# A change to a kernel

A Trainium2 kernel in raw Bass. Each change is traced through the code before it is run; then its result is given, and at the end why.

## The inputs

From the reference program:

~~~python
kernel_name = 'mk_decoder_preln_d1_seqx_r8_e9bd60'
~~~

The reference program's inputs, by name, type and shape:

~~~text
x: float32 [16, 56, 512]
ctx_4096: float32 [16, 1500, 512]
L0_attn_wq: float32 [512, 512]
L0_attn_wk: float32 [512, 128]
L0_attn_wv: float32 [512, 128]
L0_attn_wo: float32 [512, 512]
L0_xattn_Wq_d: float32 [512, 64]
L0_xattn_W_qk: float32 [64, 512]
L0_xattn_Wkv_d: float32 [512, 32]
L0_xattn_Wv_u: float32 [32, 512]
L0_ffn_gate: float32 [8, 16]
L0_ffn_kernel: float32 [512, 512]
L0_ffn_bias: float32 [512]
L0_ffn_lora_A: float32 [16, 32, 512]
L0_ffn_lora_B: float32 [16, 512, 32]
L0_ffn_lora_A_shared: float32 [32, 512]
L0_ffn_lora_B_shared: float32 [512, 32]
~~~

## The kernel

This version passes the check below. Parts that the changes do not touch are left out, as marked.

~~~python
from contextlib import ExitStack
import concourse.bass as bass
from concourse import mybir
F32 = mybir.dt.float32
F32R = mybir.dt.float32r
ALU = mybir.AluOpType
ACT = mybir.ActivationFunctionType
AX = mybir.AxisListType
B, S, D = 16, 56, 512
PAIRS = B // 2
SLOT = 64
CH = D // 128
G, R, HD = 8, 4, 16
H, L = 16, 32
LQ = D // 8
NK = 1500
KT = NK // 4
KC = 125
KG = KT // KC
HN = H * S
HALF = HN // 2
ROWT = HN // 128
KP = NK // 3
PIECES = ROWT * 3
RANK, NL = 32, 16
EPS = 1e-5
NEG = -1e30
PR = 8
STB = 3
GROUPS = 2 * KG
ADDS = 4 * KG - 1
LOOP_BODIES = 2
FIRST_LOOPED, LAST_LOOPED = 1, 6
IDENT_MADE, MASKS_MADE, PADS_MADE, ALL_MADE = 2, 6, 12, 14
PIECES_IN = [3, 3, 3, 3, 0, 0, 0, 3, 3, 3, 3, 0]
STEPS = [
    [("L0", "n"), ("A", "a"), ("N0", "n"), ("M", 2), ("T1", "n")],
    [("CT", "a"), ("M", 1), ("K", "n"), ("M", 2)],
    [("Q1", "n"), ("M", 3)],
    [("S0", "n"), ("M", 1), ("S1", "n"), ("S2", "n"), ("S3", "n")],
    [("MT", "m"), ("SE0", "n"), ("A", "b"), ("SE1", "n"), ("SN0", "n")],
    [("CT", "b"), ("SN1", "n")],
    [("V", "n"), ("P0", "n"), ("P1", "n"), ("P2", "n"), ("P3", "n"), ("XC", "f"), ("M", 2)],
    [("O1", "n"), ("Y", "f"), ("M", 2)],
    [("W1", "n"), ("M", 1), ("DN", "f"), ("N1", "n"), ("YT", "f"), ("M", 1), ("N2", "f")],
    [("T2", "n"), ("CQ", "n"), ("M", 2)],
    [("T3", "f"), ("H0", "n"), ("M", 1), ("H1", "n"), ("F1", "f")],
    [("MT", "o"), ("F2", "f"), ("H2", "n"), ("H3", "n")],
]
BANK = {"A": (0, 1), "T1": 0, "CT": (0, 1), "K": 0, "Q1": 1, "S0": 0, "S1": 1, "S2": 0, "S3": 1, "MT": 1,
        "V": 1, "P0": 0, "P1": 1, "P2": 0, "P3": 1, "O1": 0, "Y": 1, "W1": 0, "DN": 1, "YT": 0,
        "T2": 1, "CQ": 0, "T3": 1, "H0": 0, "H1": 1, "F1": 0, "F2": 0, "H2": 1, "H3": 0}
def steps_of(i, g):
    done = sum(PIECES_IN[g // GROUPS * GROUPS:g + 1])
    done += sum(w for h in range(g // GROUPS * GROUPS, g) for name, w in STEPS[h] if name == "M")
    for name, w in STEPS[g]:
        if name == "M":
            if 2 * i + g // GROUPS < B:
                yield name, range(done, done + w)
            done += w
            continue
        n = {"n": i + 1, "f": i - 1, "a": 2 * i + 1, "b": 2 * i + 2, "m": 2 * i, "o": 2 * i + 1}[w]
        if 0 <= n < (PAIRS if w in "nf" else B):
            yield name, n
def pieces_within(g):
    done = sum(PIECES_IN[g // GROUPS * GROUPS:g])
    done += sum(w for h in range(g // GROUPS * GROUPS, g) for name, w in STEPS[h] if name == "M")
    return range(done, done + PIECES_IN[g])
def decoder_layer(nc, x, ctx_t, wq, wk, wv, wo, wq_d, w_qk, wkv_d, wv_u, gate_t, kern, bias,
                  lora_a, lora_b, lora_as, lora_bs, out):
    with ExitStack() as stack:
        rates = {}
        def sb(name, shape, dt=F32):
            return stack.enter_context(nc.sbuf_tensor(name, shape, dt))
        def bank(name):
            return stack.enter_context(nc.psum_tensor(name, [128, 512], F32))
        def sem(name, per_pair):
            s = stack.enter_context(nc.semaphore(name))
            rates[s.name] = per_pair * LOOP_BODIES
            return s
# ... lines 81 to 96 left out
        acc = sb("acc", [KC, 2, H, 128])
# ... lines 98 to 107 left out
        khat = sb("khat", [128, 2, G, S])
        vhat = sb("vhat", [128, 2, G // 2, 2 * HD])
        cqt = sb("cqt", [96, 128])
        ct_f = sb("ct_f", [128, KT])
        ct_hl = sb("ct_hl", [128, 2, KT], F32R)
        mx_p = sb("mx_p", [128, PIECES])
        nm = sb("nm", [128, ROWT])
        nm_hl = sb("nm_hl", [128, 2, ROWT], F32R)
        m_t = sb("m_t", [2 * ROWT, 128])
        r_den = sb("r_den", [128, H])
        y_t = sb("y_t", [128, H // 4, 128])
        ax_t = sb("ax_t", [96, 128])
        sm = sb("sm", [128, 3, R * G])
        stats = sb("stats", [128, 3, 7])
        mv = sb("mv", [128, 3, 2])
        rstd = sb("rstd", [128, 3, 2])
        ident = sb("ident", [128, 128])
        ones = sb("ones", [128, 1])
        gmask = sb("gmask", [128, G])
        e8 = sb("e8", [128, 8])
        cmask = sb("cmask", [128, S])
        minus_half = sb("minus_half", [128, 1])
        eps_col = sb("eps_col", [128, 1])
        g8 = sb("g8", [128, PAIRS])
        gkron = sb("gkron", [128, PAIRS, 8])
        spare = ctx_sb[:, 1, :, :].rearrange("p c k -> p (c k)")
        lora_raw = [spare[:, 0:2048], spare[:, 2048:4096]]
        lora_eff = [p_ring[0:64, :, :].rearrange("p a b -> p (a b)"),
                    acc[0:64, :, :, :].rearrange("p a h s -> p (a h s)")]
        st_ps = [bank(f"st_ps{n}") for n in range(STB)]
        mx_ps = [bank(f"mx_ps{n}") for n in range(2)]
        pv_ps = bank("pv_ps")
        mi_ps = [bank(f"mi_ps{n}") for n in range(2)]
        a_eff = nc.dram_tensor("a_eff", [PAIRS, D, RANK], F32).ap()
        b_eff = nc.dram_tensor("b_eff", [PAIRS, RANK, D], F32).ap()
# ... lines 143 to 161 left out
        ln = [sem("ln0", 3), sem("ln1", 4), sem("ln2", 5)]
# ... lines 163 to 187 left out
        cq_sb = sem("cq_sb", 1)
        qh_hi = sem("qh_hi", 4)
        qh_lo = sem("qh_lo", 4)
        a_f = sem("a_f", 2)
        a_hi = sem("a_hi", 2)
        a_lo = sem("a_lo", 2)
        ct_sb = sem("ct_sb", 2)
        mt_sb = sem("mt_sb", 2)
        yu_sb = sem("yu_sb", 1)
        r_sb = sem("r_sb", 1)
        t3_sb = sem("t3_sb", 1)
        f1_sb = sem("f1_sb", 1)
        f2_sb = sem("f2_sb", 1)
        def step_bank(name, n):
            b = BANK[name]
            return mi_ps[b[n % 2] if isinstance(b, tuple) else b]
        def lora_bank(q):
            return [*st_ps, *mx_ps, pv_ps][q % 6]
        block = stack.enter_context(nc.Block())
        def counter(at):
            def due(s, count):
                assert count > 0
                return count if at[0] is None else at[0] * rates[s.name] + count
            return due
        def run_bodies(eng, at, body):
            body(0)
            with eng.Fori(0, (LAST_LOOPED - FIRST_LOOPED + 1) // LOOP_BODIES) as rnd:
                at[0] = rnd
                for i in range(FIRST_LOOPED, FIRST_LOOPED + LOOP_BODIES):
                    body(i)
                at[0] = None
            for i in range(LAST_LOOPED + 1, PAIRS + 1):
                body(i)
        @block.sync
        def _(sp):
# ... lines 223 to 225 left out
            def pair_index(n):
                return n if at[0] is None else at[0] * LOOP_BODIES + n
            def batch_index(b):
                return b if at[0] is None else at[0] * (2 * LOOP_BODIES) + b
            def load_x(n):
                if n >= 2:
                    sp.wait_ge(ln[1], due(ln[1], 4 * (n - 2) + 1))
                for h in range(2):
                    dma(x_sb[h * SLOT:h * SLOT + S, n % 2, :], x[pair_index(n), h]).then_inc(x_in[n % 2], 16)
            def load_ctx(b):
                if b >= 2:
                    sp.wait_ge(ps["A"], due(ps["A"], b - 1))
                dma(ctx_sb[:, b % 2, :, :],
                    ctx_t[batch_index(b)].rearrange("(p c) k -> p c k", c=CH)).then_inc(ctx_in[b % 2], 16)
            def load_ab(n):
                dma(a_sb[:, :, 0:RANK],
                    a_eff[pair_index(n)].rearrange("(c p) r -> p c r", p=128)).then_inc(ab_in, 16)
                dma(b_sb[0:RANK, :], b_eff[pair_index(n)]).then_inc(ab_in, 16)
            def spread_ct(b):
                for part, dst in ((0, 0), (1, L), (0, 2 * L)):
                    if dst == 0:
                        sp.wait_ge(a_hi, due(a_hi, b + 1))
                    if dst == L:
                        sp.wait_ge(a_lo, due(a_lo, b + 1))
                    for t in range(4):
                        dma(c_st[dst:dst + L, b % 4, t * KT:(t + 1) * KT].bitcast(F32),
                            ct_hl[t * L:(t + 1) * L, part, :].bitcast(F32)).then_inc(cst_in[b % 4], 16)
            def spread_m(b):
                sp.wait_ge(mt_sb, due(mt_sb, b + 1))
                for part in range(2):
                    dma(q_st[96 + part:97 + part, b // 2 % 2, b % 2, :].bitcast(F32)
                        .rearrange("a (j p) -> a j p", p=128),
                        m_t[part * ROWT:(part + 1) * ROWT, :]).then_inc(m_in[b % 2], 16)
            def store_y(n):
                sp.wait_ge(f2_sb, due(f2_sb, n + 1))
                for h in range(2):
                    dma(out[pair_index(n), h], x3n[h * SLOT:h * SLOT + S, :]).then_inc(y_out, 16)
# ... lines 263 to 305 left out
            run_bodies(sp, at, body)
            sp.wait_ge(y_out, due(y_out, 32 * PAIRS + 16))
        @block.tensor
        def _(pe):
# ... lines 310 to 312 left out
            def four_transposes(bank_, src):
                for c in range(4):
                    last = pe.transpose(bank_[:, c * 128:(c + 1) * 128], src[:, c * 128:(c + 1) * 128], ident[:, :])
                return last
            def step(name, n, i=0, g=0):
                if name == "M":
                    for p in n:
                        maxima(2 * i + g // GROUPS, p)
                if name not in BANK:
                    return
                o = step_bank(name, n)
                slot = n % 2
                if name == "T1":
                    if n:
                        pe.wait_ge(qh_lo, due(qh_lo, 4 * n))
                    pe.wait_ge(ln[0], due(ln[0], 3 * n + 3))
                    last = four_transposes(o, xn)
                elif name == "K":
                    pe.wait_ge(t1_sb, due(t1_sb, n + 1))
                    for c in range(CH):
                        last = mm(o[:, 0:128], wk_sb[:, c, :], xnt[:, c, :], start=(c == 0), stop=(c == CH - 1))
                elif name == "V":
                    if n:
                        pe.wait_ge(mt_sb, due(mt_sb, 2 * n - 1))
                    for c in range(CH):
                        last = mm(o[:, 0:128], xnt[:, c, :], wv_sb[:, c, :], start=(c == 0), stop=(c == CH - 1))
                elif name == "Q1":
                    if n:
# ... lines 341 to 355 left out
                elif name in ("P0", "P1", "P2", "P3"):
# ... lines 357 to 363 left out
                    if r >= 2:
                        pe.wait_ge(pt_sb, due(pt_sb, 4 * n + r - 1))
                    last = four_transposes(o, p1[:, r * G:(r + 1) * G, :].rearrange("p g k -> p (g k)"))
                elif name == "O1":
                    pe.wait_ge(pt_sb, due(pt_sb, 4 * n + 4))
                    for b in range(2):
                        for g in range(G // 2):
                            last = mm(o[g * 32:(g + 1) * 32, b * 256:(b + 1) * 256], vhat[:, b, g, :],
                                      p1t[:, g, :, b * SLOT:(b + 1) * SLOT], start=True, stop=True)
                elif name == "W1":
                    pe.wait_ge(o1_sb, due(o1_sb, n + 1))
                    for r in range(R):
                        last = mm(o[:, :], qt[:, r, :], wo_sb[:, r, :], start=(r == 0), stop=(r == R - 1))
                elif name == "T2":
                    if n >= 2:
                        pe.wait_ge(r_sb, due(r_sb, n - 1))
                    pe.wait_ge(ln[1], due(ln[1], 4 * n + 4))
                    last = four_transposes(o, xn)
                elif name == "CQ":
                    if n >= 2:
                        pe.wait_ge(ln[2], due(ln[2], 5 * n - 9))
                    pe.wait_ge(t2_sb, due(t2_sb, n + 1))
                    for c in range(CH):
                        last = mm(o[0:LQ, 0:128], wqd_sb[:, c, :], xnt[:, c, :], start=(c == 0), stop=(c == CH - 1))
                elif name in ("H0", "H1", "H2", "H3"):
                    k = int(name[1])
                    if k == 0:
                        pe.wait_ge(cq_sb, due(cq_sb, n + 1))
                    if k == 1 and n >= 2:
                        pe.wait_ge(t3_sb, due(t3_sb, n - 1))
                    if k == 2 and n:
                        pe.wait_ge(mt_sb, due(mt_sb, 2 * n))
                    if k == 2 and n == 0:
                        pe.wait_ge(qh_lo, due(qh_lo, 2))
                    if k == 3 and n < 2:
                        pe.wait_ge(qh_lo, due(qh_lo, 4 * n + 1))
                    if k == 3 and n >= 2:
                        pe.wait_ge(f2_sb, due(f2_sb, n - 1))
                    for h in range(4):
                        head = 4 * k + h
                        last = mm(o[0:96, h * 2 * S:(h + 1) * 2 * S], wqk_sb[:, head, :, :].rearrange("p k l -> p (k l)"),
                                  cqt[:, :].rearrange("p (b s) -> p b s", b=2)[:, :, 0:S], start=True, stop=True)
                elif name == "A":
                    if n % 2:
                        pe.wait_ge(qh_lo, due(qh_lo, 2 * n + 1))
                    elif n:
                        pe.wait_ge(s1_sb, due(s1_sb, 2 * n + 3))
                    pe.wait_ge(ctx_in[slot], due(ctx_in[slot], 16 * (n // 2 + 1)))
                    for c in range(CH):
                        for t in range(4):
                            last = mm(o[t * L:(t + 1) * L, 0:KT], wkv_sb[:, c, :],
                                      ctx_sb[:, slot, c, t * KT:(t + 1) * KT], start=(c == 0), stop=(c == CH - 1))
                elif name == "CT":
                    pe.wait_ge(a_f, due(a_f, n + 1))
                    for k in range(KG):
                        last = pe.transpose(o[0:KC, k * 128:(k + 1) * 128], ct_f[:, k * KC:(k + 1) * KC], ident[:, :])
                elif name == "MT":
                    if n % 2 == 0 and n + 2 < B:
                        pe.wait_ge(s1_sb, due(s1_sb, 2 * n + 8))
                    if n == B - 2:
                        pe.wait_ge(ct_sb, due(ct_sb, B))
                    if n % 2 and n + 1 < B:
                        pe.wait_ge(qh_lo, due(qh_lo, 2 * n + 4))
                    pe.wait_ge(nm_step, due(nm_step, 3 * n + 3))
                    last = pe.transpose(o[0:2 * ROWT, 0:128],
                                        nm_hl[:, :, :].rearrange("p a j -> p (a j)").bitcast(F32), ident[:, :])
                elif name == "Y":
                    if n >= PAIRS - 2:
                        pe.wait_ge(mt_sb, due(mt_sb, B - PAIRS + 1 + n))
                    pe.wait_ge(ox_sb, due(ox_sb, 4 * n + 4))
                    for h in range(H):
                        t, q = h % 4, h // 4
                        last = mm(o[t * 32:(t + 1) * 32, q * 2 * S:(q + 1) * 2 * S], wvu_sb[:, h * L:(h + 1) * L],
                                  ox[:, h, :, :].rearrange("p b s -> p (b s)"), start=True, stop=True)
                elif name == "DN":
                    pe.wait_ge(yu_sb, due(yu_sb, n + 1))
                    pe.wait_ge(acc_done, due(acc_done, 4 * ADDS * (n + 1)))
                    for h in range(H):
                        last = mm(o[:, h:h + 1], acc[:, slot, h, :], ones[0:KC, :], start=True, stop=True)
                elif name == "YT":
                    if n + 2 < PAIRS:
                        pe.wait_ge(ln[1], due(ln[1], 4 * n + 9))
                    elif n + 2 == PAIRS:
                        pe.wait_ge(qh_lo, due(qh_lo, 4 * PAIRS))
                    else:
                        pe.wait_ge(f2_sb, due(f2_sb, n))
                    pe.wait_ge(yu_sb, due(yu_sb, n + 1))
                    last = four_transposes(o, y_t[:, :, :].rearrange("p q s -> p (q s)"))
                elif name == "T3":
                    pe.wait_ge(ln[2], due(ln[2], 5 * n + 5))
                    last = four_transposes(o, x3n)
                elif name == "F1":
                    if n + 2 < PAIRS:
                        pe.wait_ge(qh_lo, due(qh_lo, 4 * n + 9))
                    pe.wait_ge(t3_sb, due(t3_sb, n + 1))
                    pe.wait_ge(ab_in, due(ab_in, 32 * (n + 1)))
                    for c in range(CH):
                        last = mm(o[0:2 * RANK, 0:128], a_sb[:, c, :], xnt[:, c, :],
                                  start=(c == 0), stop=(c == CH - 1))
                elif name == "F2":
                    pe.wait_ge(f1_sb, due(f1_sb, n + 1))
                    for c in range(CH):
                        mm(o[:, :], xnt[:, c, :], kern_sb[:, c, :], start=(c == 0), stop=False)
                    last = mm(o[:, :], ax_t[:, :], b_sb[:, :], start=False, stop=True)
                last.then_inc(ps[name], 1)
            def scores(b, g, t):
                unit = b * 24 + g * 4 + t
                half, k = g // KG, g % KG
                if g == 0 and t == 0:
                    pe.wait_ge(m_in[b % 2], due(m_in[b % 2], 32 * (b // 2 + 1)))
                if unit >= STB:
                    pe.wait_ge(exp_done, due(exp_done, unit - STB + 1))
                mm(st_ps[unit % STB][0:KC, 0:HALF], c_st[:, b % 4, t * KT + k * KC:t * KT + (k + 1) * KC],
                   q_st[:, b // 2 % 2, b % 2, half * HALF:(half + 1) * HALF],
                   start=True, stop=True).then_inc(st_done, 1)
            def sums(b, g):
                half, k = g // KG, g % KG
                pe.wait_ge(exp_done, due(exp_done, b * 24 + g * 4 + 4))
                if g == 0:
                    pe.wait_ge(ct_sb, due(ct_sb, b + 1))
                if k == 0 and b * 2 + half:
                    pe.wait_ge(ox_sb, due(ox_sb, b * 2 + half))
                for t in range(4):
                    unit = b * 24 + g * 4 + t
                    last = mm(pv_ps[t * L:(t + 1) * L, 0:HALF], c_nat[:, b % 4, k, t * L:(t + 1) * L],
                              p_ring[:, unit % PR, :], start=(k == 0), stop=(k == KG - 1))
                last.then_inc(pv_done, 1)
            def maxima(b, p):
                j, k = p // 3, p % 3
                if p == 0:
                    pe.wait_ge(cst_in[b % 4], due(cst_in[b % 4], 16 * 12 * (b // 4 + 1)))
                if k == 0:
                    pe.wait_ge(qh_lo, due(qh_lo, 4 * (b // 2) + ((j + 1) * 128 - 1) // (4 * S) + 1))
                if b * PIECES + p >= 2:
                    pe.wait_ge(red_done, due(red_done, b * PIECES + p - 1))
                mm(mx_ps[(b * PIECES + p) % 2][:, 0:KP], q_st[0:96, b // 2 % 2, b % 2, j * 128:(j + 1) * 128],
                   c_st[0:96, b % 4, k * KP:(k + 1) * KP], start=True, stop=True).then_inc(mx_done, 1)
            def lora_factors():
                pe.wait_ge(raw_in, due(raw_in, 16 * 3))
                pe.wait_ge(dve_c, due(dve_c, 4))
                for q in range(8):
                    if q >= 6:
                        pe.wait_ge(lora_sb, due(lora_sb, q - 5))
                    mm(lora_bank(q)[0:64, :], gkron[:, :, :].rearrange("p i e -> p (i e)"),
                       lora_raw[q // 4][:, q % 4 * 512:(q % 4 + 1) * 512], start=True, stop=True)\
                        .then_inc(lora_ps, 1)
# ... lines 510 to 523 left out
            step("V", 0)
            step("CT", 0)
            lora_factors()
            for name in ("P0", "P1", "P2", "P3", "O1", "W1", "T2", "CQ", "H0", "H1", "H2", "H3"):
                step(name, 0)
            pe.wait_ge(w_ffn, due(w_ffn, 16 * 3))
            pe.wait_ge(y_out, due(y_out, 16))
            pe.wait_ge(lora_sb, due(lora_sb, 8))
            pe.wait_ge(pool_c, due(pool_c, ALL_MADE))
            def body(i):
                for g in range(2 * GROUPS):
                    part, gg = g // GROUPS, g % GROUPS
                    bs, bm = 2 * i - 1 + part, 2 * i + part
                    todo = pieces_within(g) if bm < B else []
                    for t in range(4):
                        if 0 <= bs < B:
                            scores(bs, gg, t)
                        for p in todo[t:t + 1]:
                            maxima(bm, p)
                    bl, gl = (bs, gg - 1) if gg else (bs - 1, GROUPS - 1)
                    if 0 <= bl < B:
                        sums(bl, gl)
                    for name, n in steps_of(i, g):
                        step(name, n, i, g)
            run_bodies(pe, at, body)
        @block.scalar
        def _(act):
            at = [None]
            due = counter(at)
            def copy(dst, src, scale=1.0):
                return act.activation(dst, src, ACT.Copy, scale=scale)
            def step(name, n, i=0, g=0):
                if name == "XC":
                    act.wait_ge(ln[1], due(ln[1], 4 * n + 4))
                    if n + 2 >= PAIRS:
                        act.wait_ge(f2_sb, due(f2_sb, n))
                    copy(x3[:, :], x2_sb[:, n % 2, :]).then_inc(x3_base, 1)
                    return
                if name not in ("T1", "V", "Q1", "P0", "P1", "P2", "P3", "SE0", "SE1", "O1", "T2", "CQ", "H0", "H1", "H2",
                                "H3", "A", "CT", "MT", "Y", "T3", "F1"):
                    return
                if name in ("SE0", "SE1"):
                    k = int(name[2])
                    rows = p1[:, k * 2 * G:(k + 1) * 2 * G, 0:S]
                    act.wait_ge(soft, due(soft, 4 * n + 2 * k + 2))
                    act.activation(rows, rows, ACT.Exp).then_inc(soft_e, 1)
                    return
                o = step_bank(name, n)
                act.wait_ge(ps[name], due(ps[name], n + 1))
                if name == "T1":
                    copy(xnt[:, :, :].rearrange("p c s -> p (c s)"), o[:, :]).then_inc(t1_sb, 1)
                elif name == "V":
                    for b in range(2):
# ... lines 577 to 583 left out
                elif name[0] == "P":
                    copy(p1t[:, :, int(name[1]), :], o[:, :].rearrange("p (g s) -> p g s", g=4)).then_inc(pt_sb, 1)
                elif name == "O1":
                    copy(qt[:, :, :].rearrange("p r (b s) -> p b r s", b=2),
                         o[:, :].rearrange("p (b r s) -> p b r s", b=2, r=R)).then_inc(o1_sb, 1)
                elif name == "T2":
                    copy(xnt[:, :, :].rearrange("p c s -> p (c s)"), o[:, :]).then_inc(t2_sb, 1)
                elif name == "CQ":
                    copy(cqt[0:LQ, :], o[0:LQ, 0:128]).then_inc(cq_sb, 1)
                elif name[0] == "H":
                    k = int(name[1])
                    if n >= 2:
                        act.wait_ge(st_done, due(st_done, 24 * (2 * n - 2)))
                    for b in range(2):
                        last = copy(q_st[0:96, n % 2, b, k * 4 * S:(k + 1) * 4 * S].rearrange("p (h s) -> p h s", h=4),
                                    o[0:96, 0:448].rearrange("p (h b s) -> p b h s", b=2, s=S)[:, b])
                    last.then_inc(qh_hi, 1)
                elif name == "A":
                    if n:
                        act.wait_ge(a_lo, due(a_lo, n))
                    copy(ct_f[:, :], o[:, 0:KT]).then_inc(a_f, 1)
                elif name == "CT":
                    copy(c_nat[:, n % 4, :, :].rearrange("p k l -> p (k l)"), o[0:KC, 0:KG * 128])\
                        .then_inc(ct_sb, 1)
                elif name == "MT":
                    if n:
                        act.wait_ge(m_in[(n - 1) % 2], due(m_in[(n - 1) % 2], 32 * ((n - 1) // 2 + 1)))
                    copy(m_t[:, :], o[0:2 * ROWT, 0:128]).then_inc(mt_sb, 1)
                elif name == "Y":
                    copy(y_t[:, :, :].rearrange("p q (b s) -> p q b s", b=2)[:, :, :, 0:S],
                         o[:, 0:448].rearrange("p (q b s) -> p q b s", q=4, b=2)).then_inc(yu_sb, 1)
                elif name == "T3":
                    copy(xnt[:, :, :].rearrange("p c s -> p (c s)"), o[:, :]).then_inc(t3_sb, 1)
                elif name == "F1":
                    copy(ax_t[0:2 * RANK, :], o[0:2 * RANK, 0:128]).then_inc(f1_sb, 1)
            def exponentials(b, g):
                half = g // KG
                for t in range(4):
                    unit = b * 24 + g * 4 + t
                    act.wait_ge(st_done, due(st_done, unit + 1))
                    old = unit - PR
                    if old >= 0:
                        act.wait_ge(pv_done, due(pv_done, old // 4 + 1))
                        act.wait_ge(acc_done, due(acc_done, old // 12 * ADDS + max(old % 12, 1)))
                    act.activation(p_ring[:, unit % PR, :], st_ps[unit % STB][0:KC, 0:HALF], ACT.Exp,
                                   scale=float(L) ** -0.5).then_inc(exp_done, 1)
            def out_of_sums(b, half):
                act.wait_ge(pv_done, due(pv_done, b * 6 + half * KG + KG))
                if b % 2 == 0 and half == 0 and b:
                    act.wait_ge(ps["Y"], due(ps["Y"], b // 2))
                copy(ox[:, half * 8:half * 8 + 8, b % 2, :],
                     pv_ps[:, 0:HALF].rearrange("p (h s) -> p h s", h=8)).then_inc(ox_sb, 1)
# ... lines 636 to 638 left out
            for q in range(8):
                act.wait_ge(lora_ps, due(lora_ps, q + 1))
                copy(lora_eff[q // 4][:, q % 4 * 512:(q % 4 + 1) * 512], lora_bank(q)[0:64, :]).then_inc(lora_sb, 1)
            act.wait_ge(lora_sb, due(lora_sb, 8))
            for k, dst in enumerate((a_eff, b_eff)):
# ... lines 644 to 648 left out
            def body(i):
                for g in range(2 * GROUPS):
                    part, gg = g // GROUPS, g % GROUPS
                    bs = 2 * i - 1 + part
                    if 0 <= bs < B:
                        exponentials(bs, gg)
                    bl, gl = (bs, gg - 1) if gg else (bs - 1, GROUPS - 1)
                    if 0 <= bl < B and gl % KG == KG - 1:
                        out_of_sums(bl, gl // KG)
                    for name, n in steps_of(i, g):
                        step(name, n, i, g)
            run_bodies(act, at, body)
        @block.vector
        def _(ve):
            at = [None]
            due = counter(at)
            def statistics(which, n, src):
                s = ln[which]
                k = (3 * n, 4 * n + 1, 5 * n + 2)[which]
                ve.bn_stats(stats[:, which, 0:6], src).then_inc(s, 1)
                ve.wait_ge(s, due(s, k + 1))
                ve.tensor_copy(stats[:, which, 6:7], eps_col[:, :])
                ve.bn_aggr(mv[:, which, :], stats[:, which, 0:6]).then_inc(s, 1)
            def normalise(which, n, src, dst):
                ve.wait_ge(ln_pow[which], due(ln_pow[which], n + 1))
                ve.tensor_scalar(dst, src, mv[:, which, 0:1], rstd[:, which, 1:2], ALU.subtract, ALU.mult)\
                    .then_inc(ln[which], 1)
            def step(name, n, i=0, g=0):
                if name == "M":
# ... lines 678 to 681 left out
                if name == "L0":
                    ve.wait_ge(x_in[slot], due(x_in[slot], 32 * (n // 2 + 1)))
                    statistics(0, n, x_sb[:, slot, :])
                elif name == "N0":
                    normalise(0, n, x_sb[:, slot, :], xn[:, :])
                elif name == "N1":
                    normalise(1, n, x2_sb[:, slot, :], xn[:, :])
                elif name == "N2":
                    normalise(2, n, x3[:, :], x3n[:, :])
                elif name in ("SN0", "SN1"):
                    softmax_end(n, int(name[2]))
                if name not in BANK:
                    return
                o = step_bank(name, n)
                if name in ("K", "S0", "S1", "S2", "S3", "W1", "H0", "H1", "H2", "H3", "DN", "YT", "F2"):
                    ve.wait_ge(ps[name], due(ps[name], n + 1))
                if name == "K":
                    for b in range(2):
                        k = o[:, b * SLOT:b * SLOT + S].unsqueeze(1).to_broadcast([128, G, S])
                        ve.tensor_tensor(khat[:, b, :, :], k, gmask[:, :].unsqueeze(2).to_broadcast([128, G, S]),
                                         ALU.mult).then_inc(k_sb, 1)
                elif name in ("S0", "S1", "S2", "S3"):
                    r = int(name[1])
                    ve.tensor_tensor(p1[:, r * G:(r + 1) * G, 0:S], o[:, 0:G * S].rearrange("p (g k) -> p g k", g=G),
# ... lines 706 to 709 left out
                elif name == "W1":
                    if n >= 2:
                        ve.wait_ge(x3_base, due(x3_base, n - 1))
                    ve.tensor_tensor(x2_sb[:, slot, :], o[:, :], x_sb[:, slot, :], ALU.add).then_inc(ln[1], 1)
                    ve.wait_ge(ln[1], due(ln[1], 4 * n + 1))
                    statistics(1, n, x2_sb[:, slot, :])
                elif name[0] == "H":
                    k = int(name[1])
                    ve.wait_ge(qh_hi, due(qh_hi, 4 * n + k + 1))
                    for b in range(2):
                        q = q_st[64:96, slot, b, k * 4 * S:(k + 1) * 4 * S].rearrange("p (h s) -> p h s", h=4)
                        last = ve.tensor_tensor(q, o[64:96, 0:448].rearrange("p (h b s) -> p b h s", b=2, s=S)[:, b],
                                                q.bitcast(F32), ALU.subtract)
                    last.then_inc(qh_lo, 1)
                elif name == "A":
                    if n:
                        ve.wait_ge(cst_in[(n - 1) % 4], due(cst_in[(n - 1) % 4], 16 * 12 * ((n - 1) // 4 + 1)))
                    ve.wait_ge(a_f, due(a_f, n + 1))
                    ve.tensor_copy(ct_hl[:, 0, :], ct_f[:, :]).then_inc(a_hi, 1)
                    ve.wait_ge(a_hi, due(a_hi, n + 1))
                    ve.tensor_tensor(ct_hl[:, 1, :], ct_f[:, :], ct_hl[:, 0, :].bitcast(F32), ALU.subtract)\
                        .then_inc(a_lo, 1)
                elif name == "DN":
                    ve.reciprocal(r_den[:, :], o[:, 0:H]).then_inc(r_sb, 1)
                elif name == "YT":
                    ve.wait_ge(y_out, due(y_out, 32 * n + 16))
                    ve.wait_ge(r_sb, due(r_sb, n + 1))
                    ve.tensor_tensor(x3n[:, :].rearrange("p (h d) -> p h d", d=L), o[:, :].rearrange("p (h d) -> p h d", d=L),
                                     r_den[:, :].unsqueeze(2).to_broadcast([128, H, L]), ALU.mult).then_inc(ln[2], 1)
                    ve.wait_ge(ln[2], due(ln[2], 5 * n + 1))
                    ve.wait_ge(x3_base, due(x3_base, n + 1))
                    ve.tensor_tensor(x3[:, :], x3n[:, :], x3[:, :], ALU.add).then_inc(ln[2], 1)
                    ve.wait_ge(ln[2], due(ln[2], 5 * n + 2))
                    statistics(2, n, x3[:, :])
                elif name == "F2":
                    ve.tensor_tensor(x3n[:, :], o[:, :], x3[:, :], ALU.add).then_inc(f2_sb, 1)
            def softmax(n, k):
                rows = p1[:, k * 2 * G:(k + 1) * 2 * G, 0:S]
                most = sm[:, 0, k * 2 * G:(k + 1) * 2 * G]
                ve.wait_ge(s1_sb, due(s1_sb, 4 * n + 2 * k + 2))
                ve.tensor_reduce(most, rows, AX.X, ALU.max).then_inc(soft, 1)
                ve.wait_ge(soft, due(soft, 4 * n + 2 * k + 1))
                ve.tensor_tensor(rows, rows, most.unsqueeze(2).to_broadcast([128, 2 * G, S]), ALU.subtract)\
                    .then_inc(soft, 1)
            def softmax_end(n, k):
                rows = p1[:, k * 2 * G:(k + 1) * 2 * G, 0:S]
                total, inverse = (sm[:, j, k * 2 * G:(k + 1) * 2 * G] for j in (1, 2))
                ve.wait_ge(soft_e, due(soft_e, 2 * n + k + 1))
                ve.tensor_reduce(total, rows, AX.X, ALU.add).then_inc(soft_n, 1)
                ve.wait_ge(soft_n, due(soft_n, 6 * n + 3 * k + 1))
                ve.reciprocal(inverse, total).then_inc(soft_n, 1)
                ve.wait_ge(soft_n, due(soft_n, 6 * n + 3 * k + 2))
                ve.tensor_tensor(rows, rows, inverse.unsqueeze(2).to_broadcast([128, 2 * G, S]), ALU.mult)\
                    .then_inc(soft_n, 1)
            def reduce_piece(b, p):
                unit = b * PIECES + p
                ve.wait_ge(mx_done, due(mx_done, unit + 1))
                ve.tensor_reduce(mx_p[:, p:p + 1], mx_ps[unit % 2][:, 0:KP], AX.X, ALU.max).then_inc(red_done, 1)
                if p == PIECES - 1:
                    negated_maxima(b)
            def negated_maxima(b):
                ve.wait_ge(red_done, due(red_done, (b + 1) * PIECES))
                ve.tensor_reduce(nm[:, :], mx_p[:, :].rearrange("p (j k) -> p j k", k=3), AX.X, ALU.max, negate=True)\
                    .then_inc(nm_step, 1)
                ve.wait_ge(nm_step, due(nm_step, 3 * b + 1))
                if b:
                    ve.wait_ge(ps["MT"], due(ps["MT"], b))
                ve.tensor_copy(nm_hl[:, 0, :], nm[:, :]).then_inc(nm_step, 1)
                ve.wait_ge(nm_step, due(nm_step, 3 * b + 2))
                ve.tensor_tensor(nm_hl[:, 1, :], nm[:, :], nm_hl[:, 0, :].bitcast(F32), ALU.subtract)\
                    .then_inc(nm_step, 1)
# ... lines 781 to 797 left out
            ve.tensor_tensor(gkron[:, :, :], g8[:, :].unsqueeze(2).to_broadcast([128, PAIRS, 8]),
                             e8[:, :].unsqueeze(1).to_broadcast([128, PAIRS, 8]), ALU.mult).then_inc(dve_c, 1)
            step("SN0", 0)
            step("SN1", 0)
            for name in ("W1", "N1", "H0", "H1", "H2", "H3"):
                step(name, 0)
            def body(i):
                for g in range(2 * GROUPS):
                    part, gg = g // GROUPS, g % GROUPS
                    bm = 2 * i + part
                    if bm < B:
                        for p in pieces_within(g):
                            reduce_piece(bm, p)
                    for name, n in steps_of(i, g):
                        step(name, n, i, g)
            run_bodies(ve, at, body)
        @block.gpsimd
        def _(po):
            at = [None]
            due = counter(at)
            def add_up(b, half):
                if 0 <= b < B:
                    base = (b * 2 + half) * ADDS
                    dst = acc[:, b // 2 % 2, half * 8:(half + 1) * 8, b % 2 * SLOT:b % 2 * SLOT + S]
                for k in range(1, ADDS + 1):
                    if 0 <= b < B:
                        unit = (b * 2 + half) * 12 + k
                        po.wait_ge(exp_done, due(exp_done, unit + 1))
                        if k == 1:
                            first = p_ring[:, (unit - 1) % PR, :].rearrange("p (h s) -> p h s", s=S)
                        else:
                            po.wait_ge(acc_done, due(acc_done, base + k - 1))
                            first = dst
                        po.tensor_tensor(dst, first, p_ring[:, unit % PR, :].rearrange("p (h s) -> p h s", s=S), ALU.add).then_inc(acc_done, 1)
            def power(which, n):
                if not 0 <= n < PAIRS:
                    return
                po.wait_ge(ln[which], due(ln[which], (3 * n + 2, 4 * n + 3, 5 * n + 4)[which]))
                po.tensor_tensor(rstd[:, which, 0:1], mv[:, which, 1:2], eps_col[:, :], ALU.add)\
                    .then_inc(ln_eps[which], 1)
                po.wait_ge(ln_eps[which], due(ln_eps[which], n + 1))
                po.tensor_tensor(rstd[:, which, 1:2], rstd[:, which, 0:1], minus_half[:, :], ALU.pow)\
                    .then_inc(ln_pow[which], 1)
            made = [0]
            def make(instruction):
                made[0] += 1
                instruction.then_inc(pool_c, 1)
                po.wait_ge(pool_c, due(pool_c, made[0]))
# ... lines 846 to 866 left out
            po.wait_ge(eff_out, due(eff_out, 32))
            make(po.memset(acc[:, :, :, :], 1.0))
            assert made[0] == ALL_MADE
            power(1, 0)
            def body(i):
                power(0, i + 1)
                for half in range(2):
                    add_up(2 * i - 1, half)
                add_up(2 * i, 0)
                power(1, i + 1)
                power(2, i - 1)
                add_up(2 * i, 1)
            run_bodies(po, at, body)
def kernel(**inputs):
    import numpy as np
    import concourse.bacc as bacc
    from concourse.bass_utils import run_bass_kernel_spmd
    a = {k: np.asarray(v) for k, v in inputs.items()}
    arrays = {
        "x": a["x"].reshape(PAIRS, 2, S, D),
        "ctx_t": a["ctx_4096"].transpose(0, 2, 1),
        "wq": a["L0_attn_wq"].reshape(D, G, R, HD).transpose(0, 2, 1, 3).reshape(D, D),
        "wk": a["L0_attn_wk"],
        "wv": a["L0_attn_wv"],
        "wo": a["L0_attn_wo"].reshape(G, R, HD, D).transpose(1, 0, 2, 3).reshape(D, D),
        "wq_d": a["L0_xattn_Wq_d"],
        "w_qk": a["L0_xattn_W_qk"],
        "wkv_d": a["L0_xattn_Wkv_d"],
        "wv_u": a["L0_xattn_Wv_u"],
        "gate_t": np.repeat(a["L0_ffn_gate"].transpose(1, 0), 8, axis=0),
        "kern": a["L0_ffn_kernel"],
        "bias": a["L0_ffn_bias"].reshape(1, D),
        "lora_a": a["L0_ffn_lora_A"].transpose(0, 2, 1),
        "lora_b": a["L0_ffn_lora_B"].transpose(0, 2, 1),
        "lora_as": a["L0_ffn_lora_A_shared"].transpose(1, 0),
        "lora_bs": a["L0_ffn_lora_B_shared"].transpose(1, 0),
    }
    nc = bacc.Bacc("TRN2", target_bir_lowering=False, num_devices=1, dynamic_dma_scratch_size=1024)
    ins, feed = {}, {}
    for name, value in arrays.items():
        value = np.ascontiguousarray(value)
        feed[f"in_{name}"] = value
        ins[name] = nc.dram_tensor(f"in_{name}", value.shape, mybir.dt.from_np(value.dtype), kind="ExternalInput").ap()
    out = nc.dram_tensor("out_y", (PAIRS, 2, S, D), F32, kind="ExternalOutput").ap()
    decoder_layer(nc, **ins, out=out)
    result = run_bass_kernel_spmd(nc, [feed], core_ids=[0])
    return result.results[0]["out_y"].reshape(B, S, D)
~~~

## The check

Each version is built for the chip and then run in the instruction-level simulator with its race detector on. The run must end, and the outputs must be finite and agree with the reference within bounds. A version can fail by a data race, a semaphore race, a deadlock, NaN or inf, wrong values, a read of memory that it has not written, or a refusal by the build. The simulator fills memory that was never written with NaN and refuses most reads of bytes that still belong to an earlier tile.

## Change 1, to the kernel above

~~~diff
--- before.py
+++ after.py
@@ -32,24 +32,24 @@
 LOOP_BODIES = 2
 FIRST_LOOPED, LAST_LOOPED = 1, 6
 IDENT_MADE, MASKS_MADE, PADS_MADE, ALL_MADE = 2, 6, 12, 14
-PIECES_IN = [3, 3, 3, 3, 0, 0, 0, 3, 3, 3, 3, 0]
+PIECES_IN = [3, 3, 3, 3, 0, 0, 0, 3, 3, 0, 3, 0]
 STEPS = [
-    [("L0", "n"), ("A", "a"), ("N0", "n"), ("M", 2), ("T1", "n")],
-    [("CT", "a"), ("M", 1), ("K", "n"), ("M", 2)],
+    [("L0", "n"), ("N0", "n"), ("A", "a"), ("M", 2), ("T1", "n"), ("M", 1)],
+    [("CT", "a"), ("K", "n"), ("M", 2)],
     [("Q1", "n"), ("M", 3)],
     [("S0", "n"), ("M", 1), ("S1", "n"), ("S2", "n"), ("S3", "n")],
     [("MT", "m"), ("SE0", "n"), ("A", "b"), ("SE1", "n"), ("SN0", "n")],
     [("CT", "b"), ("SN1", "n")],
-    [("V", "n"), ("P0", "n"), ("P1", "n"), ("P2", "n"), ("P3", "n"), ("XC", "f"), ("M", 2)],
-    [("O1", "n"), ("Y", "f"), ("M", 2)],
-    [("W1", "n"), ("M", 1), ("DN", "f"), ("N1", "n"), ("YT", "f"), ("M", 1), ("N2", "f")],
-    [("T2", "n"), ("CQ", "n"), ("M", 2)],
-    [("T3", "f"), ("H0", "n"), ("M", 1), ("H1", "n"), ("F1", "f")],
-    [("MT", "o"), ("F2", "f"), ("H2", "n"), ("H3", "n")],
+    [("V", "n"), ("P0", "n"), ("P1", "n"), ("M", 1), ("P2", "n"), ("P3", "n"), ("XC", "f"), ("M", 2)],
+    [("O1", "n"), ("M", 1), ("Y", "f"), ("M", 2)],
+    [("DN", "f"), ("M", 1), ("W1", "n"), ("M", 1), ("DT", "f"), ("N1", "n")],
+    [("T2", "n"), ("YT", "f"), ("CQ", "n"), ("M", 2)],
+    [("N2", "f"), ("H0", "n"), ("M", 1), ("T3", "f"), ("H1", "n"), ("M", 1), ("F1", "f")],
+    [("MT", "o"), ("H2", "n"), ("H3", "n"), ("F2", "f")],
 ]
 BANK = {"A": (0, 1), "T1": 0, "CT": (0, 1), "K": 0, "Q1": 1, "S0": 0, "S1": 1, "S2": 0, "S3": 1, "MT": 1,
-        "V": 1, "P0": 0, "P1": 1, "P2": 0, "P3": 1, "O1": 0, "Y": 1, "W1": 0, "DN": 1, "YT": 0,
-        "T2": 1, "CQ": 0, "T3": 1, "H0": 0, "H1": 1, "F1": 0, "F2": 0, "H2": 1, "H3": 0}
+        "V": 1, "P0": 0, "P1": 1, "P2": 0, "P3": 1, "O1": 0, "Y": 1, "W1": 0, "DN": 1, "DT": 1, "YT": 1,
+        "T2": 0, "CQ": 0, "T3": 0, "H0": 1, "H1": 1, "F1": 0, "F2": 0, "H2": 0, "H3": 1}
 def steps_of(i, g):
     done = sum(PIECES_IN[g // GROUPS * GROUPS:g + 1])
     done += sum(w for h in range(g // GROUPS * GROUPS, g) for name, w in STEPS[h] if name == "M")
@@ -114,6 +114,7 @@
         nm = sb("nm", [128, ROWT])
         nm_hl = sb("nm_hl", [128, 2, ROWT], F32R)
         m_t = sb("m_t", [2 * ROWT, 128])
+        den = sb("den", [128, 512])
         r_den = sb("r_den", [128, H])
         y_t = sb("y_t", [128, H // 4, 128])
         ax_t = sb("ax_t", [96, 128])
@@ -122,7 +123,7 @@
         mv = sb("mv", [128, 3, 2])
         rstd = sb("rstd", [128, 3, 2])
         ident = sb("ident", [128, 128])
-        ones = sb("ones", [128, 1])
+        ones = sb("ones", [128, L])
         gmask = sb("gmask", [128, G])
         e8 = sb("e8", [128, 8])
         cmask = sb("cmask", [128, S])
@@ -194,6 +195,7 @@
         ct_sb = sem("ct_sb", 2)
         mt_sb = sem("mt_sb", 2)
         yu_sb = sem("yu_sb", 1)
+        dn_sb = sem("dn_sb", 1)
         r_sb = sem("r_sb", 1)
         t3_sb = sem("t3_sb", 1)
         f1_sb = sem("f1_sb", 1)
@@ -323,8 +325,10 @@
                 o = step_bank(name, n)
                 slot = n % 2
                 if name == "T1":
-                    if n:
-                        pe.wait_ge(qh_lo, due(qh_lo, 4 * n))
+                    if n >= 2:
+                        pe.wait_ge(f2_sb, due(f2_sb, n - 1))
+                    if n == 1:
+                        pe.wait_ge(qh_lo, due(qh_lo, 3))
                     pe.wait_ge(ln[0], due(ln[0], 3 * n + 3))
                     last = four_transposes(o, xn)
                 elif name == "K":
@@ -375,13 +379,9 @@
                     for r in range(R):
                         last = mm(o[:, :], qt[:, r, :], wo_sb[:, r, :], start=(r == 0), stop=(r == R - 1))
                 elif name == "T2":
-                    if n >= 2:
-                        pe.wait_ge(r_sb, due(r_sb, n - 1))
                     pe.wait_ge(ln[1], due(ln[1], 4 * n + 4))
                     last = four_transposes(o, xn)
                 elif name == "CQ":
-                    if n >= 2:
-                        pe.wait_ge(ln[2], due(ln[2], 5 * n - 9))
                     pe.wait_ge(t2_sb, due(t2_sb, n + 1))
                     for c in range(CH):
                         last = mm(o[0:LQ, 0:128], wqd_sb[:, c, :], xnt[:, c, :], start=(c == 0), stop=(c == CH - 1))
@@ -389,23 +389,23 @@
                     k = int(name[1])
                     if k == 0:
                         pe.wait_ge(cq_sb, due(cq_sb, n + 1))
-                    if k == 1 and n >= 2:
-                        pe.wait_ge(t3_sb, due(t3_sb, n - 1))
-                    if k == 2 and n:
+                    if k == 0 and n >= 2:
+                        pe.wait_ge(ln[2], due(ln[2], 5 * n - 9))
+                    if k == 1:
+                        pe.wait_ge(qh_lo, due(qh_lo, 4 * n + 1))
+                    if k == 2 and n >= 2:
+                        pe.wait_ge(f1_sb, due(f1_sb, n - 1))
+                    if k == 3 and n:
                         pe.wait_ge(mt_sb, due(mt_sb, 2 * n))
-                    if k == 2 and n == 0:
+                    if k == 3 and n == 0:
                         pe.wait_ge(qh_lo, due(qh_lo, 2))
-                    if k == 3 and n < 2:
-                        pe.wait_ge(qh_lo, due(qh_lo, 4 * n + 1))
-                    if k == 3 and n >= 2:
-                        pe.wait_ge(f2_sb, due(f2_sb, n - 1))
                     for h in range(4):
                         head = 4 * k + h
                         last = mm(o[0:96, h * 2 * S:(h + 1) * 2 * S], wqk_sb[:, head, :, :].rearrange("p k l -> p (k l)"),
                                   cqt[:, :].rearrange("p (b s) -> p b s", b=2)[:, :, 0:S], start=True, stop=True)
                 elif name == "A":
                     if n % 2:
-                        pe.wait_ge(qh_lo, due(qh_lo, 2 * n + 1))
+                        pe.wait_ge(qh_lo, due(qh_lo, 2 * n + 2))
                     elif n:
                         pe.wait_ge(s1_sb, due(s1_sb, 2 * n + 3))
                     pe.wait_ge(ctx_in[slot], due(ctx_in[slot], 16 * (n // 2 + 1)))
@@ -438,29 +438,31 @@
                 elif name == "DN":
                     pe.wait_ge(yu_sb, due(yu_sb, n + 1))
                     pe.wait_ge(acc_done, due(acc_done, 4 * ADDS * (n + 1)))
-                    for h in range(H):
-                        last = mm(o[:, h:h + 1], acc[:, slot, h, :], ones[0:KC, :], start=True, stop=True)
+                    for t in range(4):
+                        last = mm(o[t * L:(t + 1) * L, :], ones[0:KC, :], acc[:, slot, t:H:4, :], start=True, stop=True)
+                elif name == "DT":
+                    pe.wait_ge(dn_sb, due(dn_sb, n + 1))
+                    for q in range(H // 4):
+                        last = mm(o[:, q * 4:(q + 1) * 4], den[:, q * 128:(q + 1) * 128], ident[:, 0:128:L],
+                                  start=True, stop=True)
                 elif name == "YT":
-                    if n + 2 < PAIRS:
-                        pe.wait_ge(ln[1], due(ln[1], 4 * n + 9))
-                    elif n + 2 == PAIRS:
-                        pe.wait_ge(qh_lo, due(qh_lo, 4 * PAIRS))
-                    else:
-                        pe.wait_ge(f2_sb, due(f2_sb, n))
+                    pe.wait_ge(r_sb, due(r_sb, n + 1))
                     pe.wait_ge(yu_sb, due(yu_sb, n + 1))
                     last = four_transposes(o, y_t[:, :, :].rearrange("p q s -> p (q s)"))
                 elif name == "T3":
+                    if n + 2 >= PAIRS:
+                        pe.wait_ge(f2_sb, due(f2_sb, n))
                     pe.wait_ge(ln[2], due(ln[2], 5 * n + 5))
                     last = four_transposes(o, x3n)
                 elif name == "F1":
-                    if n + 2 < PAIRS:
-                        pe.wait_ge(qh_lo, due(qh_lo, 4 * n + 9))
                     pe.wait_ge(t3_sb, due(t3_sb, n + 1))
                     pe.wait_ge(ab_in, due(ab_in, 32 * (n + 1)))
                     for c in range(CH):
                         last = mm(o[0:2 * RANK, 0:128], a_sb[:, c, :], xnt[:, c, :],
                                   start=(c == 0), stop=(c == CH - 1))
                 elif name == "F2":
+                    if n + 2 < PAIRS:
+                        pe.wait_ge(qh_lo, due(qh_lo, 4 * n + 11))
                     pe.wait_ge(f1_sb, due(f1_sb, n + 1))
                     for c in range(CH):
                         mm(o[:, :], xnt[:, c, :], kern_sb[:, c, :], start=(c == 0), stop=False)
@@ -535,14 +537,14 @@
                     part, gg = g // GROUPS, g % GROUPS
                     bs, bm = 2 * i - 1 + part, 2 * i + part
                     todo = pieces_within(g) if bm < B else []
+                    bl, gl = (bs, gg - 1) if gg else (bs - 1, GROUPS - 1)
                     for t in range(4):
                         if 0 <= bs < B:
                             scores(bs, gg, t)
                         for p in todo[t:t + 1]:
                             maxima(bm, p)
-                    bl, gl = (bs, gg - 1) if gg else (bs - 1, GROUPS - 1)
-                    if 0 <= bl < B:
-                        sums(bl, gl)
+                        if t == 1 and 0 <= bl < B:
+                            sums(bl, gl)
                     for name, n in steps_of(i, g):
                         step(name, n, i, g)
             run_bodies(pe, at, body)
@@ -560,7 +562,7 @@
                     copy(x3[:, :], x2_sb[:, n % 2, :]).then_inc(x3_base, 1)
                     return
                 if name not in ("T1", "V", "Q1", "P0", "P1", "P2", "P3", "SE0", "SE1", "O1", "T2", "CQ", "H0", "H1", "H2",
-                                "H3", "A", "CT", "MT", "Y", "T3", "F1"):
+                                "H3", "A", "CT", "MT", "Y", "DN", "T3", "F1"):
                     return
                 if name in ("SE0", "SE1"):
                     k = int(name[2])
@@ -612,6 +614,8 @@
                 elif name == "Y":
                     copy(y_t[:, :, :].rearrange("p q (b s) -> p q b s", b=2)[:, :, :, 0:S],
                          o[:, 0:448].rearrange("p (q b s) -> p q b s", q=4, b=2)).then_inc(yu_sb, 1)
+                elif name == "DN":
+                    copy(den[:, :], o[:, :]).then_inc(dn_sb, 1)
                 elif name == "T3":
                     copy(xnt[:, :, :].rearrange("p c s -> p (c s)"), o[:, :]).then_inc(t3_sb, 1)
                 elif name == "F1":
@@ -693,7 +697,7 @@
                 if name not in BANK:
                     return
                 o = step_bank(name, n)
-                if name in ("K", "S0", "S1", "S2", "S3", "W1", "H0", "H1", "H2", "H3", "DN", "YT", "F2"):
+                if name in ("K", "S0", "S1", "S2", "S3", "W1", "H0", "H1", "H2", "H3", "DT", "YT", "F2"):
                     ve.wait_ge(ps[name], due(ps[name], n + 1))
                 if name == "K":
                     for b in range(2):
@@ -729,7 +733,7 @@
                     ve.wait_ge(a_hi, due(a_hi, n + 1))
                     ve.tensor_tensor(ct_hl[:, 1, :], ct_f[:, :], ct_hl[:, 0, :].bitcast(F32), ALU.subtract)\
                         .then_inc(a_lo, 1)
-                elif name == "DN":
+                elif name == "DT":
                     ve.reciprocal(r_den[:, :], o[:, 0:H]).then_inc(r_sb, 1)
                 elif name == "YT":
                     ve.wait_ge(y_out, due(y_out, 32 * n + 16))
@@ -815,11 +819,11 @@
         def _(po):
             at = [None]
             due = counter(at)
-            def add_up(b, half):
+            def add_up(b, half, since=1, until=ADDS):
                 if 0 <= b < B:
                     base = (b * 2 + half) * ADDS
                     dst = acc[:, b // 2 % 2, half * 8:(half + 1) * 8, b % 2 * SLOT:b % 2 * SLOT + S]
-                for k in range(1, ADDS + 1):
+                for k in range(since, until + 1):
                     if 0 <= b < B:
                         unit = (b * 2 + half) * 12 + k
                         po.wait_ge(exp_done, due(exp_done, unit + 1))
@@ -874,8 +878,9 @@
                     add_up(2 * i - 1, half)
                 add_up(2 * i, 0)
                 power(1, i + 1)
+                add_up(2 * i, 1, until=3)
                 power(2, i - 1)
-                add_up(2 * i, 1)
+                add_up(2 * i, 1, since=4)
             run_bodies(po, at, body)
 def kernel(**inputs):
     import numpy as np
~~~

### Trace

1. The hunks, in order.
   - `PIECES_IN` and `STEPS`: piece counts change, and steps are reordered on the engines that walk `STEPS`. New step `DT`.
   - `BANK`: T2, H2, T3 use mi bank 0; YT, H0, H3, DN, DT use bank 1.
   - New `den` [128,512]; `ones` widens to [128,32]; new semaphore `dn_sb`, rate 1 per pair.
   - PE waits: T1, T2, CQ, H0-H3, A, YT, T3, F1, F2.
   - DN becomes four 512-column matmuls; DT is new.
   - `sums` moves inside the `t` loop, after t = 1.
   - ACT gains a DN copy; VE's reciprocal moves from DN to DT.
   - Pool: `add_up` is split around `power(2, i - 1)`.

2. Piece counts. PIECES = 7*3 = 21. First half: PIECES_IN gives 3+3+3+3+0+0 = 12; the M steps give (2+1)+2+3+1 = 9; sum 21. Second half: 0+3+3+0+3+0 = 9; M gives 3+3+2+2+2 = 12; sum 21. Both ranges are consecutive, so `maxima` and `reduce_piece` number them alike.

3. DN arithmetic. For t, `ones[0:KC, :]` is [125,32] and `acc[:, slot, t:H:4, :]` is [125,4,128]: output 32 partitions by 512 columns, one bank. Column block q belongs to head 4q+t. The four t cover partitions 0-127, so `den[:, :]` is fully written before DT, which waits `dn_sb` n+1. DT multiplies `den` block q, transposed, by `ident` columns 0, 32, 64, 96, putting head 4q+t in column q*4+t. `r_den[:, h]` keeps its meaning. Pad columns of `acc` hold 1.0 from the memset, so no reciprocal of zero arises. The fill of `ones` is left out.

4. Bank 0 order on PE in body i (n = i+1, f = i-1): T1, K, S0, S2, A(2i+2), CT(2i+2), P0, P2, O1, W1, T2, CQ, T3(f), F1(f), H2, F2(f), then T1 of the next body. Bank 1: A(2i+1), CT, Q1, S1, S3, MT(2i), V, P1, P3, Y(f), DN(f), DT(f), YT(f), H0, H1, MT(2i+1), H3.

5. Is bank 1 released each time?
   - DT waits `dn_sb`, the read of DN. YT waits `r_sb` n+1, the read of DT.
   - H0 (n >= 2) waits `ln[2]` 5n-9 = 5(n-2)+1, YT's read by VE. For n = 0, 1 there is no f, and P3 was released through O1's `pt_sb` wait.
   - H1 waits `qh_lo` 4n+1. MT(1) waits 2*1+4 = 6, H1 of pair 1. H3 waits `mt_sb` 2n.
   - A(2i+1) waits 2(2i+1)+2 = 4i+4, which is H3 of pair i.
   
   These close; Q1's own waits are left out.

6. Is bank 0 released? T2 waits `ln[1]` 4n+4, and W1's read precedes that normalise. CQ waits `t2_sb`; H0 waits `cq_sb`, so T3 follows CQ's read. F1 waits `t3_sb`. H2 waits `f1_sb` n-1 = f+1. F2 waits `qh_lo` 4f+11 = 4(f+2)+3, H2 of the same body. The remaining one is T1 after the last body's F2.

7. T1: `if n >= 2: pe.wait_ge(f2_sb, due(f2_sb, n - 1))`. Which F2 does that name? The only printed increment is VE's `ve.tensor_tensor(x3n[:, :], o[:, :], x3[:, :], ALU.add).then_inc(f2_sb, 1)`, after `ps["F2"]`. `store_y(n)` waits for n+1, so F2 of pair k makes the count k+1.
   - Body 0: T1 has n = 1 and takes the `qh_lo` 3 branch, satisfied by the prologue's H2(0). F2 would be pair -1, so `steps_of` skips it. `f2_sb` stays 0.
   - Body 1, rnd 0: T1 has n = 2, count 0*2 + 1 = 1. F2(0) belongs to f = i-1 = 0, in this same body 1, at g = 11. T1 stands at g = 0.
   - General body i: T1 requires i, while earlier bodies supply F2 pairs 0..i-2, that is i-1.
   
   So T1 waits for an F2 of its own body.

8. Could F2(0) get ahead of that wait? PE's stream is one program: the wait at g = 0 precedes F2's matmuls at g = 11. The Trainium skill's page on the big picture says each engine has its own instruction stream and program counter, and the TensorE page lets only LDWEIGHTS be pulled ahead while matmuls stay in program order. VE waits `ps["F2"]` n+1, which only PE's F2 increments. Could a left-out prologue line have run F2(0)? The printed PE prologue reaches H0-H3 of pair 0, and `steps_of(1, 11)` already yields F2(0); f = 0 also needs DN's `acc_done` for batches 0 and 1, and batch 1's `add_up` runs in body 1. No earlier F2(0) is possible. The old H3 wait used `f2_sb` n-1 too, but H3 stood after F2 in the same group, where the count was right.

9. Remaining places, briefly.
   - `sums(bl, gl)` after t = 1 waits for exponentials of the preceding group, whose scores were issued in the preceding group; its `ox_sb` producer follows exponentials of groups already scored. It adds no cycle.
   - Pool: `power(2, i - 1)` after three adds needs YT(f), which follows DN's `acc_done` 4*11*(n+1) = 44i, supplied by batches up to 2i-1 earlier on Pool. Group gg = 5 needs only adds up to 3 of that half. That closes.
   - ACT's DN copy follows Y's in both queues; engine order agrees with PE's.

10. Weighing. Steps 2 to 6 and 9 reveal no conflict on the printed lines. Step 7 is certain on every schedule: in body 1, PE stops at T1's `f2_sb` wait, no further matmul is issued, and ACT, VE, Pool and SP run dry behind it. No race, NaN or wrong value is met in body 0 before it. The forecast is a hang.

Verdict before the run: it deadlocks (chance of passing: 3 in 100).

### Result

The version deadlocked.

~~~text
DeadlockException: Deadlock detected!
simulate(): machine quiescent with 7 timeline(s) still parked — deadlock:
  Core 0: DVE waits for PE, PE waits for DVE.
  The program has branches, so an instruction said to be still to come may never run.
  Core 0: DVE is stuck at I-4622 (TensorReduce, kernel.py:771): mx_done (Sem136) is 47 and must be >= 48. PE I-863 (Matmult, kernel.py:501) adds 1 on each pass of its loop, and PE is stuck in that loop at I-6374; 125 more instructions would add to it.
  Core 0: PE is stuck at I-6374 (FusedRegOps, just before kernel.py:317): f2_sb (Sem193) is 0 and must be >= 1. DVE I-4910 (TensorTensor, kernel.py:749) would add 1, but comes 144 instructions after I-4622, where DVE is stuck; 3 more instructions would add to it.
  Core 0: SP is stuck at I-194 (DMACopy, kernel.py:258): mt_sb (Sem187) is 2 and must be >= 3. ACT I-3169 (Activation, kernel.py:556) would add 1, but comes 69 instructions after I-3024, where ACT is stuck; 5 more instructions would add to it.
  Core 0: PL is stuck at I-5523 (RegisterAlu, just before kernel.py:835): exp_done (Sem132) is 28 and must be >= 29. ACT I-2981 (Activation, kernel.py:632) adds 1 on each pass of its loop, and ACT is stuck in that loop at I-3024; 167 more instructions would add to it.
  Core 0: ACT is stuck at I-3024 (Activation, kernel.py:556): ps_T1 (Sem140) is 2 and must be >= 3. PE I-937 (Matmult, kernel.py:317) would add 1, but comes 4 instructions after I-6374, where PE is stuck; 1 more instruction would add to it.
~~~

## Trying a fix

Step 7 names this fault: PE's stop just before line 317, with f2_sb at 0 and 1 required, is T1's wait in body 1. DVE I-4910 is the F2 addition that the wait needs; DVE itself is parked on mx_done 47, behind PE.

~~~diff
--- before.py
+++ after.py
@@ -326,8 +326,6 @@
                 slot = n % 2
                 if name == "T1":
-                    if n >= 2:
-                        pe.wait_ge(f2_sb, due(f2_sb, n - 1))
-                    if n == 1:
-                        pe.wait_ge(qh_lo, due(qh_lo, 3))
+                    if n:
+                        pe.wait_ge(qh_lo, due(qh_lo, 4 * n - 1))
                     pe.wait_ge(ln[0], due(ln[0], 3 * n + 3))
                     last = four_transposes(o, xn)
@@ -748,4 +746,5 @@
                 elif name == "F2":
                     ve.tensor_tensor(x3n[:, :], o[:, :], x3[:, :], ALU.add).then_inc(f2_sb, 1)
+                    ve.wait_ge(f2_sb, due(f2_sb, n + 1))
             def softmax(n, k):
                 rows = p1[:, k * 2 * G:(k + 1) * 2 * G, 0:S]
~~~

T1 now waits for H2 of pair n-1, already issued. VE finishes F2 before the next N0, so T1's `ln[0]` wait also covers the last F2's reads of bank 0 and `x3`. A direct count n-2 would be 0 in the loop's first body, which `due` refuses. The new wait needs only VE's own addition. Later bodies were never run, and left-out SP waits or the fill of `ones` could hide another fault. Chance of passing: 82 in 100.

The patched version passed the check.

The run confirms that, with T1 freed of its own body's F2, every body finishes and the check passes; the patched version was not run on a chip. It cures the fault but adds more order than needed. In body i PE's A(2i+1) stands before T1 and already waits for `qh_lo` 4i+4, one more than T1's `4 * n - 1` with n = i+1, so that T1 wait adds nothing. The new VE wait also holds L0 behind the end of F2, although L0 uses nothing that F2 writes. No run tested either line alone.

## Why change 1 failed

The rule comes from the code and the message: a wait must not need an increment that depends on work which comes later on the waiting in-order engine. The increment may be made elsewhere, as here, and the circle still closes.

Before the change, T1 waited for H3 of the previous body, and H3's own F2 wait stood after F2 in its group. The same n-1 was safe there.

A chip would hang too (not run): the Trainium skill's page on debugging hangs names unsatisfiable semaphore waits as a usual cause.

The trace in hindsight. Step 7 decided it, and its counts hold: T1 asks for i where earlier bodies supply i-1. Step 8 asked whether left-out prologue lines could run F2(0) earlier and closed that from the printed lines; the message's zero count agrees. Step 5 left Q1's unprinted waits open. The patched version leaves those waits as they were and passes, which settles that doubt for the check.

To carry over. When a wait in a software-pipelined loop moves or names another semaphore, count the increments that need no work which comes later on the waiting in-order engine, and compare that count with the awaited one. Here the copied n-1 held after F2 in the same body, while T1 at the head of the body could expect only n-2.
